# A change to a kernel

A Trainium2 kernel in raw Bass. Each change is traced through the code before it is run; then its result is given, and at the end why.

## The inputs

From the reference program:

~~~python
kernel_name = 'mk_cond_resid_d1_seqx_r4_8652c8'
_drawn_inputs = setup_inputs
def setup_inputs(seed: int=0):
    np.random.seed(seed)
    _w = jnp.asarray
    def _rec_inputs():
        import jax
        import jax.numpy as jnp
        _rk = jax.random.key(seed)
        x = 0.0001044 + 1 * jax.random.normal(jax.random.fold_in(_rk, 1), (32, 256, 256), jnp.float32)
        _lenS = 256 - jax.random.randint(jax.random.fold_in(_rk, 7), (32,), 0, max(1, 256 // 4) + 1, jnp.int32)
        _lenS2 = 256 - jax.random.randint(jax.random.fold_in(_rk, 8), (32,), 0, max(1, 256 // 4) + 1, jnp.int32)
        cond_1024 = 0.00141218 + 0.997886 * jax.random.normal(jax.random.fold_in(_rk, 11), (32, 256), jnp.float32)
        return (x, cond_1024)
    x, cond_1024 = _rec_inputs()
    def _L0_cond_setup():
        import jax, jax.numpy as jnp
        import numpy as np
        B, T, C = (64, 128, 256)
        key = jax.random.key(seed)
        ks = jax.random.split(key, 17)
        s_in = 1.0 / np.sqrt(C)
        def lin(kw, kb, fan_in):
            s = 1.0 / np.sqrt(fan_in)
            W = jax.random.uniform(kw, (C, fan_in), jnp.float32, -s, s)
            b = jax.random.uniform(kb, (C,), jnp.float32, -s, s)
            return (W, b)
        Wxz, bxz = lin(ks[0], ks[1], C)
        Whz, bhz = lin(ks[2], ks[3], C)
        Wxr, bxr = lin(ks[4], ks[5], C)
        Whr, bhr = lin(ks[6], ks[7], C)
        Wxh, bxh = lin(ks[8], ks[9], C)
        Whh, bhh = lin(ks[10], ks[11], C)
        Whq, bhq = lin(ks[12], ks[13], C)
        X = jax.random.normal(ks[14], (B, T, C), jnp.float32)
        h0 = jax.random.normal(ks[15], (B, C), jnp.float32)
        return {'X': X, 'h0': h0, 'Wxz': Wxz, 'bxz': bxz, 'Whz': Whz, 'bhz': bhz, 'Wxr': Wxr, 'bxr': bxr, 'Whr': Whr, 'bhr': bhr, 'Wxh': Wxh, 'bxh': bxh, 'Whh': Whh, 'bhh': bhh, 'Whq': Whq, 'bhq': bhq}
    _L0_cond_all = _L0_cond_setup()
    _L0_cond_in = {k: v for k, v in _L0_cond_all.items() if k in ('Wxz', 'bxz', 'Whz', 'bhz', 'Wxr', 'bxr', 'Whr', 'bhr', 'Wxh', 'bxh', 'Whh', 'bhh', 'Whq', 'bhq')}
    del _L0_cond_all
    return {'x': x, 'cond_1024': cond_1024, 'L0_cond_Wxz': _L0_cond_in['Wxz'], 'L0_cond_bxz': _L0_cond_in['bxz'], 'L0_cond_Whz': _L0_cond_in['Whz'], 'L0_cond_bhz': _L0_cond_in['bhz'], 'L0_cond_Wxr': _L0_cond_in['Wxr'], 'L0_cond_bxr': _L0_cond_in['bxr'], 'L0_cond_Whr': _L0_cond_in['Whr'], 'L0_cond_bhr': _L0_cond_in['bhr'], 'L0_cond_Wxh': _L0_cond_in['Wxh'], 'L0_cond_bxh': _L0_cond_in['bxh'], 'L0_cond_Whh': _L0_cond_in['Whh'], 'L0_cond_bhh': _L0_cond_in['bhh'], 'L0_cond_Whq': _L0_cond_in['Whq'], 'L0_cond_bhq': _L0_cond_in['bhq']}
def setup_inputs(seed=0):
    import zlib
    import numpy as np
    out = dict(_drawn_inputs(seed))
    spreads = {}
    factors = {'L0_cond_bxz': 21.65,
     'L0_cond_Whz': 3.845,
     'L0_cond_bhz': 23.279,
     'L0_cond_Wxr': 8.0,
     'L0_cond_bxr': 64.0,
     'L0_cond_Whr': 40.972,
     'L0_cond_bhr': 64.0,
     'L0_cond_bxh': 3.155,
     'L0_cond_bhh': 3.53}
    for name, (base, spread) in spreads.items():
        noise = np.random.default_rng([zlib.crc32(name.encode()), seed]).standard_normal(out[name].shape)
        drawn = base * np.exp(spread * noise) if base else spread * noise
        out[name] = jnp.asarray(drawn.astype(out[name].dtype))
    for name, factor in factors.items():
        out[name] = (out[name] * factor).astype(out[name].dtype)
    return out
~~~

## The kernel

This version passes the check below.

~~~python
import concourse.bass as bass
from concourse import mybir
from contextlib import ExitStack
B = 32
T = 256
C = 256
P = 128
K = C // P
NQ = P // B
CS = 2
NC = T // CS
W = CS * B
SLOTS = 2 * CS
NIT = NC // 2
PAD = 2
DMA = 16
R, N, Z = range(3)
WARM = 60
AHEAD = ((1, 0),)
def gru_kernel(nc, xt, xr, h0t, wx, whz, whr, whh, whq, bx, bh, bq, out):
    fp32 = mybir.dt.float32
    bf16 = mybir.dt.bfloat16
    ALU = mybir.AluOpType
    ACT = mybir.ActivationFunctionType
    ctx = ExitStack()
    with ctx:
        def sb(name, shape, dt=fp32):
            return ctx.enter_context(nc.sbuf_tensor(name, shape, dt))
        def banks(name, n):
            return ctx.enter_context(nc.psum_tensor(name, [P, n, 512], fp32))
        def sem(name):
            return ctx.enter_context(nc.semaphore(name))
        wx_sb = sb("wx_sb", [P, 3, K, C])
        whz_sb = sb("whz_sb", [P, K, C])
        whr_sb = sb("whr_sb", [P, K, C])
        whh_sb = sb("whh_sb", [P, K, C])
        whq_sb = sb("whq_sb", [P, K, C])
        bx_sb = sb("bx_sb", [P, K, 3])
        bh_sb = sb("bh_sb", [P, K, 3])
        b_sb = sb("b_sb", [P, K, 3])
        bq_sb = sb("bq_sb", [P, P])
        ones_sb = sb("ones_sb", [P, P], bf16)
        act_warm = sb("act_warm", [1, 1])
        res_seen = sb("res_seen", [1, 1])
        xt_sb = sb("xt_sb", [P, 2, K, W])
        xres_sb = sb("xres_sb", [P, 2, P])
        o_sb = sb("o_sb", [P, 2, P])
        h_sb = sb("h_sb", [P, K, SLOTS, B])
        r_sb = sb("r_sb", [P, K, B])
        rh_sb = sb("rh_sb", [P, K, B])
        z_sb = sb("z_sb", [P, K, B])
        zh_sb = sb("zh_sb", [P, K, B])
        c_sb = sb("c_sb", [P, K, B])
        u_sb = sb("u_sb", [P, K, B])
        r_ps = banks("r_ps", K)
        c_ps = banks("c_ps", K)
        z_ps = [banks(f"z_ps{p}", 1) for p in range(2)]
        y_ps = [banks(f"y_ps{p}", 1) for p in range(2)]
        s_wx = [sem(f"s_wx{gate}") for gate in (R, N, Z)]
        s_whz = sem("s_whz")
        s_whr = sem("s_whr")
        s_whh = sem("s_whh")
        s_whq = sem("s_whq")
        s_b = sem("s_b")
        s_bq = sem("s_bq")
        s_init = sem("s_init")
        s_xt = [sem(f"s_xt{p}") for p in range(2)]
        s_rows = [sem(f"s_rows{p}") for p in range(2)]
        s_ones = sem("s_ones")
        s_warm = sem("s_warm")
        s_bias = sem("s_bias")
        s_seed0 = sem("s_seed0")
        s_seed_r = sem("s_seed_r")
        s_seed_c = sem("s_seed_c")
        s_seed_z = sem("s_seed_z")
        s_seed_y = sem("s_seed_y")
        s_xt_used = sem("s_xt_used")
        s_r_ps = [sem(f"s_r_ps{o}") for o in range(K)]
        s_z_ps = sem("s_z_ps")
        s_c_ps = [sem(f"s_c_ps{o}") for o in range(K)]
        s_y_ps = sem("s_y_ps")
        s_r = [sem(f"s_r{o}") for o in range(K)]
        s_z = sem("s_z")
        s_c = [sem(f"s_c{o}") for o in range(K)]
        s_rh = [sem(f"s_rh{k}") for k in range(K)]
        s_u = [sem(f"s_u{k}") for k in range(K)]
        s_h = [sem(f"s_h{k}") for k in range(K)]
        s_zh = sem("s_zh")
        s_res = sem("s_res")
        block = ctx.enter_context(nc.Block())
        @block.sync
        def _(sp):
            sp.dma_start(xt_sb[:, 0], xt[PAD]).then_inc(s_xt[0], DMA)
            sp.dma_start(wx_sb[:, R], wx[R]).then_inc(s_wx[R], DMA)
            sp.dma_start(wx_sb[:, Z], wx[Z]).then_inc(s_wx[Z], DMA)
            sp.dma_start(whz_sb[:], whz).then_inc(s_whz, DMA)
            sp.dma_start(xt_sb[:, 1], xt[PAD + 1]).then_inc(s_xt[1], DMA)
            sp.dma_start(whq_sb[:], whq).then_inc(s_whq, DMA)
            for p in range(2):
                sp.dma_start(xres_sb[:, p], xr[p]).then_inc(s_rows[p], DMA)
            with sp.Fori(0, NIT) as i:
                for p in range(2):
                    c = i * 2 + p
                    sp.wait_ge(s_xt_used, c + 1)
                    sp.dma_start(xt_sb[:, p], xt[c + 2 + PAD]).then_inc(s_xt[p], DMA)
                    sp.wait_ge(s_res, c * CS + 2 * CS)
                    sp.dma_start(out[c], o_sb[:, p]).then_inc(s_rows[p], DMA)
                    sp.dma_start(xres_sb[:, p], xr[c + PAD]).then_inc(s_rows[p], DMA)
            for p in range(2):
                sp.wait_ge(s_res, (NC + p + 2) * CS)
                sp.dma_start(out[NC + p], o_sb[:, p]).then_inc(s_rows[p], DMA)
            for p in range(2):
                sp.wait_ge(s_xt[p], DMA * (NIT + 1))
                sp.wait_ge(s_rows[p], DMA * 2 * (NIT + 1))
        @block.scalar
        def _(act):
            act.dma_start(bx_sb[:], bx).then_inc(s_b, DMA)
            act.dma_start(bh_sb[:], bh).then_inc(s_b, DMA)
            act.dma_start(wx_sb[:, N], wx[N]).then_inc(s_wx[N], DMA)
            act.dma_start(h_sb[:, :, SLOTS - 1], h0t).then_inc(s_init, DMA)
            act.dma_start(whr_sb[:], whr).then_inc(s_whr, DMA)
            act.dma_start(whh_sb[:], whh).then_inc(s_whh, DMA)
            act.dma_start(bq_sb[:], bq).then_inc(s_bq, DMA)
            act.wait_ge(s_ones, 1)
            nc.scalar.activation(act_warm[:], ones_sb[0:1, 0:1], ACT.Sigmoid)
            def seed(ps, gate):
                return nc.scalar.copy(ps, b_sb[:, :, gate:gate + 1].to_broadcast([P, K, W]))
            def z_view(p):
                return z_ps[p][:, 0, 0:K * W].rearrange("p (o c) -> p o c", o=K)
            def seed_y(p):
                return nc.scalar.copy(y_ps[p][:, 0, 0:P], bq_sb[:])
            act.wait_ge(s_bias, 1)
            act.wait_ge(s_warm, 1)
            seed(c_ps[:, :, 0:W], N).then_inc(s_seed0, 1)
            seed(r_ps[:, :, 0:W], R).then_inc(s_seed0, 1)
            seed(z_view(0), Z).then_inc(s_seed0, 1)
            seed(c_ps[:, :, W:2 * W], N).then_inc(s_seed_c, CS)
            seed(z_view(1), Z).then_inc(s_seed_z, CS)
            act.wait_ge(s_bq, DMA)
            seed_y(1).then_inc(s_seed_y, CS)
            with act.Fori(0, NIT) as i:
                for u in range(SLOTS):
                    t = i * SLOTS + u
                    p, s = divmod(u, CS)
                    here = slice(B * u, B * u + B)
                    for o in range(K):
                        act.wait_ge(s_r_ps[o], t + 1)
                        nc.scalar.activation(r_sb[:, o], r_ps[:, o, here], ACT.Sigmoid).then_inc(s_r[o], 1)
                    if s == 0:
                        seed(r_ps[:, :, W * (1 - p):W * (1 - p) + W], R).then_inc(s_seed_r, CS)
                    act.wait_ge(s_z_ps, t + 1)
                    nc.scalar.activation(z_sb[:], z_view(p)[:, :, B * s:B * s + B], ACT.Sigmoid).then_inc(s_z, 1)
                    if s == CS - 1:
                        act.wait_ge(s_res, t + CS)
                        seed_y(p).then_inc(s_seed_y, CS)
                    for o in range(K):
                        act.wait_ge(s_c_ps[o], t + 1)
                        nc.scalar.activation(c_sb[:, o], c_ps[:, o, here], ACT.Tanh).then_inc(s_c[o], 1)
                    if s == CS - 1:
                        act.wait_ge(s_xt[p], (i + 2) * DMA)
                        for o in range(K):
                            act.wait_ge(s_c[o], t + 1)
                        seed(c_ps[:, :, W * p:W * p + W], N).then_inc(s_seed_c, CS)
                        seed(z_view(p), Z).then_inc(s_seed_z, CS)
        @block.vector
        def _(dve):
            nc.vector.memset(ones_sb[:], 1.0).then_inc(s_ones, 1)
            dve.wait_ge(s_b, 2 * DMA)
            nc.vector.tensor_tensor(b_sb[:], bx_sb[:], bh_sb[:], ALU.add).then_inc(s_bias, 1)
            dve.wait_ge(s_init, DMA)
            for k in range(K):
                nc.vector.memset(u_sb[:, k], 0.0).then_inc(s_u[k], 1)
                nc.vector.memset(h_sb[:, k, CS], 0.0).then_inc(s_h[k], 1)
            nc.vector.memset(res_seen[:], 0.0).then_inc(s_res, CS)
            def residual(p, chunk, row_dmas):
                dve.wait_ge(s_rows[p], row_dmas)
                dve.wait_ge(s_y_ps, chunk + PAD + 1)
                nc.vector.tensor_tensor(o_sb[:, p], y_ps[p][:, 0, 0:P], xres_sb[:, p], ALU.add).then_inc(s_res, CS)
            with dve.Fori(0, NIT) as i:
                for u in range(SLOTS):
                    t = i * SLOTS + u
                    p, s = divmod(u, CS)
                    old = h_sb[:, :, (u - 1) % SLOTS]
                    new = h_sb[:, :, u]
                    for k in range(K):
                        dve.wait_ge(s_h[k], t + 1)
                        dve.wait_ge(s_r[k], t + 1)
                        nc.vector.tensor_tensor(rh_sb[:, k], r_sb[:, k], old[:, k], ALU.mult).then_inc(s_rh[k], 1)
                    dve.wait_ge(s_z, t + 1)
                    nc.vector.tensor_tensor(zh_sb[:], z_sb[:], old, ALU.mult).then_inc(s_zh, 1)
                    for k in range(K):
                        dve.wait_ge(s_c[k], t + 1)
                        nc.vector.scalar_tensor_tensor(u_sb[:, k], z_sb[:, k], 1.0, c_sb[:, k],
                                                       ALU.subtract, ALU.mult, reverse0=True).then_inc(s_u[k], 1)
                    dve.wait_ge(s_zh, t + 1)
                    for k in range(K):
                        dve.wait_ge(s_u[k], t + 2)
                        nc.vector.tensor_tensor(new[:, k], zh_sb[:, k], u_sb[:, k], ALU.add).then_inc(s_h[k], 1)
                    if s == 0:
                        residual(p, i * 2 + p - PAD, i * (2 * DMA) + DMA)
            for p in range(2):
                residual(p, NC + p - PAD, NIT * (2 * DMA) + DMA)
        @block.tensor
        def _(pe):
            def mm(ps, weights, moving, start=False, **kw):
                return nc.tensor.matmul(ps, weights, moving, start=start, stop=False, skip_group_check=True, **kw)
            def columns(ps, cols, w, k, o, moving, start=False):
                for j in range(NQ):
                    last = mm(ps[B * j:B * j + B, cols], w[:, k, P * o + B * j:P * o + B * j + B], moving,
                              start=start, tile_position=(0, B * j))
                return last
            def x_piece(p, gate, piece):
                o, k = divmod(piece, K)
                if gate == Z:
                    ps, cols = z_ps[p][:, 0], slice(W * o, W * o + W)
                else:
                    ps, cols = (r_ps if gate == R else c_ps)[:, o], slice(W * p, W * p + W)
                return columns(ps, cols, wx_sb[:, gate], k, o, xt_sb[:, p, k])
            def y_piece(p, k):
                for j in range(NQ):
                    half, step = divmod(j, CS)
                    last = mm(y_ps[p][B * j:B * j + B, 0, 0:P], h_sb[:, k, CS * p + step], whq_sb[:, k, P * half:P * half + P],
                              tile_position=(0, B * j))
                return last
            def r_part(u, k, o, moving):
                return columns(r_ps[:, o], slice(B * u, B * u + B), whr_sb, k, o, moving)
            warm_banks = [ps[:, o] for ps in (r_ps, c_ps) for o in range(K)]
            warm_banks += [ps[p][:, 0] for ps in (z_ps, y_ps) for p in range(2)]
            pe.wait_ge(s_ones, 1)
            for n in range(WARM):
                warm = mm(warm_banks[n % len(warm_banks)][:, 0:P], ones_sb[:], ones_sb[:], start=True)
                if n == WARM - 2:
                    warm.then_inc(s_y_ps, 1)
            warm.then_inc(s_warm, 1)
            pe.wait_ge(s_xt[0], DMA)
            pe.wait_ge(s_seed0, 3)
            pe.wait_ge(s_seed_c, CS)
            for gate in (R, N, Z):
                pe.wait_ge(s_wx[gate], DMA)
                for piece in range(2 * K):
                    last = x_piece(0, gate, piece)
            last.then_inc(s_xt_used, 1)
            pe.wait_ge(s_whr, DMA)
            pe.wait_ge(s_init, DMA)
            for k, o in AHEAD:
                r_part(0, k, o, h_sb[:, k, SLOTS - 1])
            pe.wait_ge(s_whz, DMA)
            pe.wait_ge(s_whh, DMA)
            pe.wait_ge(s_whq, DMA)
            pe.wait_ge(s_xt[1], DMA)
            with pe.Fori(0, NIT) as i:
                for u in range(SLOTS):
                    t = i * SLOTS + u
                    p, s = divmod(u, CS)
                    q = 1 - p
                    old = h_sb[:, :, (u - 1) % SLOTS]
                    pieces = (2 * s, 2 * s + 1)
                    pe.wait_ge(s_u[1], t + 1)
                    r_part(u, 1, 0, u_sb[:, 1])
                    pe.wait_ge(s_h[0], t + 1)
                    r_part(u, 0, 0, old[:, 0]).then_inc(s_r_ps[0], 1)
                    r_part(u, 0, 1, old[:, 0])
                    pe.wait_ge(s_h[1], t + 1)
                    r_part(u, 1, 1, old[:, 1]).then_inc(s_r_ps[1], 1)
                    if s == 0:
                        pe.wait_ge(s_seed_c, t + 1)
                    x_piece(q, N, pieces[0])
                    for o in range(K):
                        for k in range(K):
                            z_mm = columns(z_ps[p][:, 0], slice(W * o + B * s, W * o + B * s + B), whz_sb, k, o, old[:, k])
                    z_mm.then_inc(s_z_ps, 1)
                    x_piece(q, N, pieces[1])
                    if s == 0:
                        pe.wait_ge(s_seed_z, t + 1)
                    x_piece(q, Z, pieces[0])
                    for k in range(K):
                        pe.wait_ge(s_rh[k], t + 1)
                        for o in range(K):
                            c_mm = columns(c_ps[:, o], slice(B * u, B * u + B), whh_sb, k, o, rh_sb[:, k])
                            if k == K - 1:
                                c_mm.then_inc(s_c_ps[o], 1)
                    x_piece(q, Z, pieces[1])
                    if s == 0:
                        pe.wait_ge(s_seed_r, t + 1)
                    for piece in pieces:
                        x_mm = x_piece(q, R, piece)
                    if s == CS - 1:
                        x_mm.then_inc(s_xt_used, 1)
                    pe.wait_ge(s_zh, t + 1)
                    for k, o in AHEAD:
                        r_part((u + 1) % SLOTS, k, o, zh_sb[:, k])
                    if s == 0:
                        pe.wait_ge(s_seed_y, t + 1)
                    y_mm = y_piece(q, s)
                    if s == CS - 1:
                        y_mm.then_inc(s_y_ps, 1)
            pe.wait_ge(s_seed_y, T + 1)
            for k in range(K):
                pe.wait_ge(s_h[k], T + 1)
            for k in range(K):
                y_mm = y_piece(1, k)
            y_mm.then_inc(s_y_ps, 1)
def kernel(x, cond_1024, L0_cond_Wxz, L0_cond_bxz, L0_cond_Whz, L0_cond_bhz, L0_cond_Wxr, L0_cond_bxr,
           L0_cond_Whr, L0_cond_bhr, L0_cond_Wxh, L0_cond_bxh, L0_cond_Whh, L0_cond_bhh, L0_cond_Whq,
           L0_cond_bhq):
    import numpy as np
    import concourse.bacc as bacc
    from concourse.bass_utils import run_bass_kernel_spmd
    def contraction_first(w):
        return np.asarray(w).T.reshape(K, P, C).transpose(1, 0, 2)
    x = np.asarray(x)
    def gate_biases(*b):
        return np.stack([np.asarray(v) for v in b]).reshape(3, K, P).transpose(2, 1, 0)
    chunks = x.transpose(2, 1, 0).reshape(K, P, NC, W).transpose(2, 1, 0, 3)
    rows = x.reshape(B, NC, CS, K, P).transpose(1, 3, 2, 0, 4).reshape(NC, P, P)
    arrays = {
        "xt": np.pad(chunks, ((PAD, PAD), (0, 0), (0, 0), (0, 0))),
        "xr": np.pad(rows, ((PAD, 0), (0, 0), (0, 0))),
        "h0t": np.asarray(cond_1024).T.reshape(K, P, B).transpose(1, 0, 2),
        "wx": np.stack([contraction_first(w) for w in (L0_cond_Wxr, L0_cond_Wxh, L0_cond_Wxz)]),
        "whz": contraction_first(L0_cond_Whz),
        "whr": contraction_first(L0_cond_Whr),
        "whh": contraction_first(L0_cond_Whh),
        "whq": contraction_first(L0_cond_Whq),
        "bx": gate_biases(L0_cond_bxr, L0_cond_bxh, L0_cond_bxz),
        "bh": gate_biases(L0_cond_bhr, L0_cond_bhh, L0_cond_bhz),
        "bq": np.repeat(np.asarray(L0_cond_bhq).reshape(K, P), CS * B, axis=0),
    }
    nc = bacc.Bacc("TRN2", target_bir_lowering=False, num_devices=1)
    args, feed = [], {}
    for name, a in arrays.items():
        a = np.ascontiguousarray(a)
        feed[f"in_{name}_dram"] = a
        args.append(nc.dram_tensor(f"in_{name}_dram", a.shape, mybir.dt.from_np(a.dtype),
                                   kind="ExternalInput").ap())
    args.append(nc.dram_tensor("out_dram", (NC + PAD, P, P), mybir.dt.float32, kind="ExternalOutput").ap())
    gru_kernel(nc, *args)
    r = run_bass_kernel_spmd(nc, [feed], core_ids=[0])
    rows = r.results[0]["out_dram"][PAD:]
    return rows.reshape(NC, K, CS, B, P).transpose(3, 0, 2, 1, 4).reshape(B, T, C)
~~~

## The check

Each version is built for the chip and then run in the instruction-level simulator with its race detector on. The run must end, and the outputs must be finite and agree with the reference within bounds. A version can fail by a data race, a semaphore race, a deadlock, NaN or inf, wrong values, a read of memory that it has not written, or a refusal by the build. The simulator fills memory that was never written with NaN and refuses most reads of bytes that still belong to an earlier tile.

## Change 1, to the kernel above

~~~diff
--- before.py
+++ after.py
@@ -46,16 +46,15 @@
         xres_sb = sb("xres_sb", [P, 2, P])
         o_sb = sb("o_sb", [P, 2, P])
         h_sb = sb("h_sb", [P, K, SLOTS, B])
-        r_sb = sb("r_sb", [P, K, B])
         rh_sb = sb("rh_sb", [P, K, B])
         z_sb = sb("z_sb", [P, K, B])
         zh_sb = sb("zh_sb", [P, K, B])
-        c_sb = sb("c_sb", [P, K, B])
         u_sb = sb("u_sb", [P, K, B])
         r_ps = banks("r_ps", K)
         c_ps = banks("c_ps", K)
-        z_ps = [banks(f"z_ps{p}", 1) for p in range(2)]
-        y_ps = [banks(f"y_ps{p}", 1) for p in range(2)]
+        z_ps = banks("z_ps", 1)
+        y_ps = banks("y_ps", 1)
+        act_ps = banks("act_ps", K)
         s_wx = [sem(f"s_wx{gate}") for gate in (R, N, Z)]
         s_whz = sem("s_whz")
         s_whr = sem("s_whr")
@@ -79,6 +78,7 @@
         s_z_ps = sem("s_z_ps")
         s_c_ps = [sem(f"s_c_ps{o}") for o in range(K)]
         s_y_ps = sem("s_y_ps")
+        s_xz_ps = sem("s_xz_ps")
         s_r = [sem(f"s_r{o}") for o in range(K)]
         s_z = sem("s_z")
         s_c = [sem(f"s_c{o}") for o in range(K)]
@@ -126,9 +126,9 @@
             def seed(ps, gate):
                 return nc.scalar.copy(ps, b_sb[:, :, gate:gate + 1].to_broadcast([P, K, W]))
             def z_view(p):
-                return z_ps[p][:, 0, 0:K * W].rearrange("p (o c) -> p o c", o=K)
+                return z_ps[:, 0, K * W * p:K * W * p + K * W].rearrange("p (o c) -> p o c", o=K)
             def seed_y(p):
-                return nc.scalar.copy(y_ps[p][:, 0, 0:P], bq_sb[:])
+                return nc.scalar.copy(y_ps[:, 0, P * p:P * p + P], bq_sb[:])
             act.wait_ge(s_bias, 1)
             act.wait_ge(s_warm, 1)
             seed(c_ps[:, :, 0:W], N).then_inc(s_seed0, 1)
@@ -145,23 +145,23 @@
                     here = slice(B * u, B * u + B)
                     for o in range(K):
                         act.wait_ge(s_r_ps[o], t + 1)
-                        nc.scalar.activation(r_sb[:, o], r_ps[:, o, here], ACT.Sigmoid).then_inc(s_r[o], 1)
+                        nc.scalar.activation(act_ps[:, o, 0:B], r_ps[:, o, here], ACT.Sigmoid).then_inc(s_r[o], 1)
                     if s == 0:
                         seed(r_ps[:, :, W * (1 - p):W * (1 - p) + W], R).then_inc(s_seed_r, CS)
                     act.wait_ge(s_z_ps, t + 1)
                     nc.scalar.activation(z_sb[:], z_view(p)[:, :, B * s:B * s + B], ACT.Sigmoid).then_inc(s_z, 1)
-                    if s == CS - 1:
-                        act.wait_ge(s_res, t + CS)
-                        seed_y(p).then_inc(s_seed_y, CS)
                     for o in range(K):
                         act.wait_ge(s_c_ps[o], t + 1)
-                        nc.scalar.activation(c_sb[:, o], c_ps[:, o, here], ACT.Tanh).then_inc(s_c[o], 1)
+                        nc.scalar.activation(act_ps[:, o, B:2 * B], c_ps[:, o, here], ACT.Tanh).then_inc(s_c[o], 1)
                     if s == CS - 1:
                         act.wait_ge(s_xt[p], (i + 2) * DMA)
                         for o in range(K):
                             act.wait_ge(s_c[o], t + 1)
                         seed(c_ps[:, :, W * p:W * p + W], N).then_inc(s_seed_c, CS)
+                        act.wait_ge(s_xz_ps, t + 1)
                         seed(z_view(p), Z).then_inc(s_seed_z, CS)
+                        act.wait_ge(s_y_ps, t + 1)
+                        seed_y(p).then_inc(s_seed_y, CS)
         @block.vector
         def _(dve):
             nc.vector.memset(ones_sb[:], 1.0).then_inc(s_ones, 1)
@@ -172,10 +172,10 @@
                 nc.vector.memset(u_sb[:, k], 0.0).then_inc(s_u[k], 1)
                 nc.vector.memset(h_sb[:, k, CS], 0.0).then_inc(s_h[k], 1)
             nc.vector.memset(res_seen[:], 0.0).then_inc(s_res, CS)
-            def residual(p, chunk, row_dmas):
+            def residual(p, y_count, row_dmas):
                 dve.wait_ge(s_rows[p], row_dmas)
-                dve.wait_ge(s_y_ps, chunk + PAD + 1)
-                nc.vector.tensor_tensor(o_sb[:, p], y_ps[p][:, 0, 0:P], xres_sb[:, p], ALU.add).then_inc(s_res, CS)
+                dve.wait_ge(s_y_ps, y_count)
+                nc.vector.tensor_tensor(o_sb[:, p], y_ps[:, 0, P * p:P * p + P], xres_sb[:, p], ALU.add).then_inc(s_res, CS)
             with dve.Fori(0, NIT) as i:
                 for u in range(SLOTS):
                     t = i * SLOTS + u
@@ -183,23 +183,22 @@
                     old = h_sb[:, :, (u - 1) % SLOTS]
                     new = h_sb[:, :, u]
                     for k in range(K):
-                        dve.wait_ge(s_h[k], t + 1)
                         dve.wait_ge(s_r[k], t + 1)
-                        nc.vector.tensor_tensor(rh_sb[:, k], r_sb[:, k], old[:, k], ALU.mult).then_inc(s_rh[k], 1)
+                        nc.vector.tensor_tensor(rh_sb[:, k], act_ps[:, k, 0:B], old[:, k], ALU.mult).then_inc(s_rh[k], 1)
                     dve.wait_ge(s_z, t + 1)
                     nc.vector.tensor_tensor(zh_sb[:], z_sb[:], old, ALU.mult).then_inc(s_zh, 1)
                     for k in range(K):
                         dve.wait_ge(s_c[k], t + 1)
-                        nc.vector.scalar_tensor_tensor(u_sb[:, k], z_sb[:, k], 1.0, c_sb[:, k],
+                        nc.vector.scalar_tensor_tensor(u_sb[:, k], z_sb[:, k], 1.0, act_ps[:, k, B:2 * B],
                                                        ALU.subtract, ALU.mult, reverse0=True).then_inc(s_u[k], 1)
                     dve.wait_ge(s_zh, t + 1)
                     for k in range(K):
                         dve.wait_ge(s_u[k], t + 2)
                         nc.vector.tensor_tensor(new[:, k], zh_sb[:, k], u_sb[:, k], ALU.add).then_inc(s_h[k], 1)
                     if s == 0:
-                        residual(p, i * 2 + p - PAD, i * (2 * DMA) + DMA)
+                        residual(p, t + 1, i * (2 * DMA) + DMA)
             for p in range(2):
-                residual(p, NC + p - PAD, NIT * (2 * DMA) + DMA)
+                residual(p, T + CS * p, NIT * (2 * DMA) + DMA)
         @block.tensor
         def _(pe):
             def mm(ps, weights, moving, start=False, **kw):
@@ -212,29 +211,29 @@
             def x_piece(p, gate, piece):
                 o, k = divmod(piece, K)
                 if gate == Z:
-                    ps, cols = z_ps[p][:, 0], slice(W * o, W * o + W)
+                    ps, cols = z_ps[:, 0], slice(K * W * p + W * o, K * W * p + W * o + W)
                 else:
                     ps, cols = (r_ps if gate == R else c_ps)[:, o], slice(W * p, W * p + W)
                 return columns(ps, cols, wx_sb[:, gate], k, o, xt_sb[:, p, k])
             def y_piece(p, k):
                 for j in range(NQ):
                     half, step = divmod(j, CS)
-                    last = mm(y_ps[p][B * j:B * j + B, 0, 0:P], h_sb[:, k, CS * p + step], whq_sb[:, k, P * half:P * half + P],
+                    last = mm(y_ps[B * j:B * j + B, 0, P * p:P * p + P], h_sb[:, k, CS * p + step], whq_sb[:, k, P * half:P * half + P],
                               tile_position=(0, B * j))
                 return last
             def r_part(u, k, o, moving):
                 return columns(r_ps[:, o], slice(B * u, B * u + B), whr_sb, k, o, moving)
             warm_banks = [ps[:, o] for ps in (r_ps, c_ps) for o in range(K)]
-            warm_banks += [ps[p][:, 0] for ps in (z_ps, y_ps) for p in range(2)]
+            warm_banks += [ps[:, 0] for ps in (z_ps, y_ps)]
             pe.wait_ge(s_ones, 1)
             for n in range(WARM):
-                warm = mm(warm_banks[n % len(warm_banks)][:, 0:P], ones_sb[:], ones_sb[:], start=True)
-                if n == WARM - 2:
-                    warm.then_inc(s_y_ps, 1)
+                warm = mm(warm_banks[n % len(warm_banks)][:, P * (n // len(warm_banks) % 2):][:, 0:P], ones_sb[:], ones_sb[:],
+                          start=n < len(warm_banks))
             warm.then_inc(s_warm, 1)
             pe.wait_ge(s_xt[0], DMA)
             pe.wait_ge(s_seed0, 3)
             pe.wait_ge(s_seed_c, CS)
+            pe.wait_ge(s_seed_z, CS)
             for gate in (R, N, Z):
                 pe.wait_ge(s_wx[gate], DMA)
                 for piece in range(2 * K):
@@ -265,21 +264,29 @@
                     if s == 0:
                         pe.wait_ge(s_seed_c, t + 1)
                     x_piece(q, N, pieces[0])
+                    if s == 0:
+                        pe.wait_ge(s_seed_z, t + 1)
                     for o in range(K):
                         for k in range(K):
-                            z_mm = columns(z_ps[p][:, 0], slice(W * o + B * s, W * o + B * s + B), whz_sb, k, o, old[:, k])
+                            first_col = K * W * p + W * o + B * s
+                            z_mm = columns(z_ps[:, 0], slice(first_col, first_col + B), whz_sb, k, o, old[:, k])
                     z_mm.then_inc(s_z_ps, 1)
                     x_piece(q, N, pieces[1])
                     if s == 0:
-                        pe.wait_ge(s_seed_z, t + 1)
-                    x_piece(q, Z, pieces[0])
+                        pe.wait_ge(s_seed_y, t + 1)
+                    else:
+                        pe.wait_ge(s_res, t + CS)
+                    y_piece(q, s).then_inc(s_y_ps, 1)
                     for k in range(K):
                         pe.wait_ge(s_rh[k], t + 1)
                         for o in range(K):
                             c_mm = columns(c_ps[:, o], slice(B * u, B * u + B), whh_sb, k, o, rh_sb[:, k])
                             if k == K - 1:
                                 c_mm.then_inc(s_c_ps[o], 1)
-                    x_piece(q, Z, pieces[1])
+                    pe.wait_ge(s_z, t + 1)
+                    for piece in pieces:
+                        xz_mm = x_piece(q, Z, piece)
+                    xz_mm.then_inc(s_xz_ps, 1)
                     if s == 0:
                         pe.wait_ge(s_seed_r, t + 1)
                     for piece in pieces:
@@ -289,17 +296,12 @@
                     pe.wait_ge(s_zh, t + 1)
                     for k, o in AHEAD:
                         r_part((u + 1) % SLOTS, k, o, zh_sb[:, k])
-                    if s == 0:
-                        pe.wait_ge(s_seed_y, t + 1)
-                    y_mm = y_piece(q, s)
-                    if s == CS - 1:
-                        y_mm.then_inc(s_y_ps, 1)
             pe.wait_ge(s_seed_y, T + 1)
             for k in range(K):
                 pe.wait_ge(s_h[k], T + 1)
+            pe.wait_ge(s_res, T + 2 * CS)
             for k in range(K):
-                y_mm = y_piece(1, k)
-            y_mm.then_inc(s_y_ps, 1)
+                y_piece(1, k).then_inc(s_y_ps, 1)
 def kernel(x, cond_1024, L0_cond_Wxz, L0_cond_bxz, L0_cond_Whz, L0_cond_bhz, L0_cond_Wxr, L0_cond_bxr,
            L0_cond_Whr, L0_cond_bhr, L0_cond_Wxh, L0_cond_bxh, L0_cond_Whh, L0_cond_bhh, L0_cond_Whq,
            L0_cond_bhq):
~~~

### Trace

1. Hunks in order.
- SBUF/PSUM: `r_sb`, `c_sb` go; `z_ps`, `y_ps` become one bank each; `act_ps` takes K=2 banks.
- New semaphore `s_xz_ps`.
- `z_view`, `seed_y`: slot p becomes columns 128p..128p+127 of the shared bank.
- ACT loop: sigmoid r to `act_ps[:, o, 0:B]`, tanh to `act_ps[:, o, B:2*B]`; `seed_y` moves to the end; its `s_res` wait goes; waits on `s_xz_ps`, `s_y_ps` are added.
- `residual` takes `y_count`.
- DVE loop: `dve.wait_ge(s_h[k], t + 1)` goes; operands come from `act_ps`; counts `t + 1`, `T + CS * p`.
- PE: new columns; warm loop covers both halves with `start` on the first round only; the warm `s_y_ps` increment goes; prologue waits on `s_seed_z`.
- PE loop: `y_piece` moves earlier and increments every step; both Z pieces follow `s_z`; epilogue waits on `s_res`.

2. Space and operands. Banks: 2+2+1+1+2 = 8, the full count. ACT writes fp32 into PSUM. `tensor_tensor(rh_sb, act_ps, old)` and the `scalar_tensor_tensor` each have one PSUM input, which the Trainium skill, PSUM — Partial Sum Buffer, allows. Both `act_ps` regions are written by ACT before `s_r[k]`/`s_c[k]` release DVE.

3. Written-bits. Six warm banks. n=0..5 use `start=True` on columns 0..127 (bank bits cleared); n=6..11 write columns 128..255 without start, overwriting and setting bits. All later matmuls use columns 0..255 and accumulate onto ACT seeds with bits set. Seeds follow `s_warm`, incremented by the last matmul, and matmuls complete in order. Bits are sound.

4. Removed `s_h[k]` wait. Is DVE's read of `old[:, k]` ordered after its own write? `s_r[0]` at t+1 needs `s_r_ps[0]`, incremented after `pe.wait_ge(s_h[0], t + 1)`; `s_r_ps[1]` follows `pe.wait_ge(s_h[1], t + 1)`. The chain closes for `rh`, and `zh` comes after both `s_r` waits. At t=0, `dve.wait_ge(s_init, DMA)` covers slot 3.

5. `act_ps` bank k, ACT against DVE. Sigmoid write at t vs DVE's `u` read at t-1: `s_h[k]` ≥ t+1 implies `dve.wait_ge(s_u[k], t + 2)` of step t-1 passed, and PE waited `s_h[k]` before `s_r_ps[k]`. Tanh write at t vs `rh` read at t: `c_mm` follows `s_rh[0]` and `s_rh[1]`. DVE's `u` read waits `s_c[k]`. No overlap in either bank.

6. `z_ps` bank, PE against ACT. `s_seed_z`: 2 after the prologue, +2 at each odd t. Prologue: PE now waits both z seeds before `x_piece(0, Z)`. `z_mm` at t=0 needs ≥1; t=2 needs 3, met by the seed of t=1 (value 4); t=254 needs 255, met at 256. `z_mm` at odd t vs sigmoid of t-1: PE passed `pe.wait_ge(s_z, t)`. Sigmoid waits `s_z_ps`; X pieces wait `s_z` ≥ t+1; the seed waits `s_xz_ps` ≥ t+1, one increment per step. The seed overwriting slot p follows the sigmoid read through `s_z` → `s_xz_ps`. This bank is fully chained.

7. `y_ps` bank, counts. `s_y_ps` = t+1 after step t's `y_piece`. `s_res` = 2 initially, +2 per residual at even t. `s_seed_y` = 2, +2 at odd t.
- t=0: PE waits seed ≥1, writes slot 1, `s_y_ps`=1. DVE `residual(0, 1, 16)` reads slot 0 (warm data, finite, padding chunk); `s_res`=4.
- t=1: PE waits `s_res` ≥ 3, met at 4, writes slot 1, `s_y_ps`=2. ACT waits 2, seeds slot 0; this follows the residual through PE, replacing the removed `s_res` wait. `s_seed_y`=4.
- t=2: PE waits 3, writes slot 0, `s_y_ps`=3. DVE reads slot 1 after it. Slot 1 is complete since t=1.
- t=254 (p=1): PE writes slot 0; residual reads slot 1, `s_res` = 2+2·128 = 258. t=255: PE waits 257, writes slot 0, `s_y_ps`=256; ACT seeds slot 1.
Inside the loop the accesses form the chain PE, DVE, PE, ACT.

8. Data for the earlier `y_piece(q, s)`: it reads `h_sb[:, k=s, CS*q + step]`. At t=2 slots 0,1 hold h of t=0,1; PE waited `s_h[0]` and `s_h[1]` ≥ t+1. Overwrite: DVE writes slot u at t after `s_c`, hence after `c_mm`(t), later than the earlier `y_piece` reads in matmul order. At t=0, slot 2 is memset under `s_h`, slot 3 under `s_init`. Closed.

9. Epilogue of the `y_ps` bank. DVE runs `residual(0, T + 0 = 256, ...)`: it waits `s_rows[0]` ≥ 2064 and `s_y_ps` ≥ 256, and reads `y_ps[:, 0, 0:128]` on all partitions. ACT at t=255 runs `act.wait_ge(s_y_ps, t + 1)` = 256 and writes `y_ps[:, 0, 128:256]`. Both are released by the same count. Does anything else order them? In the loop, the residual waited for the next PE write, itself behind `s_seed_y`; here `T + CS * 0` names the write before the seed. DVE reaches this residual after `new` of t=255, which needs no signal of ACT later than `s_c`. ACT, after tanh, still waits `s_xt[1]`, seeds c, waits `s_xz_ps`, seeds z, then seeds y. `s_rows[0]` reaches 2064 through SP at c=126, gated by `s_res` ≥ 256, earlier than t=255. DVE never waits on `s_seed_y`, and ACT no longer waits on `s_res`. So an ACT write and a DVE read of one bank, same quadrants, disjoint columns, are unordered. The same page states that such a pair collides even on disjoint columns. In the passing version the two slots were separate banks.

10. Rest of the epilogue. PE waits `s_seed_y` ≥ 257 (258) and `s_res` ≥ 260, which `residual(0)` delivers; its two pieces bring `s_y_ps` to 258; `residual(1)` waits T+2 = 258. SP waits `s_res` ≥ 260 and 262. All counts are reachable.

11. Deadlock check in the loop. PE at odd t waits `s_res` ≥ t+2: the residual of t-1 needs `s_rows[p]`, whose stores need `s_res` from two residuals earlier, and SP's `s_xt_used` ≥ c+1 comes from the prologue at c=0 and from an earlier odd step after that: at t=4, `s_rows[0]` ≥ 48 comes from c=0, needing `s_xt_used` ≥ 1 and `s_res` ≥ 4, both met. ACT's `s_xt[p]` ≥ (i+2)·16 at t=1 comes from c=0 as well; at t=3 from c=1 needing `s_xt_used` ≥ 2 (t=1) and SP past `s_res` ≥ 4. PE's `s_z` wait needs only `s_z_ps` and ACT's earlier work. No cycle.

12. Semaphore steps. Waits at odd targets (3, 257) are met by single +2 increments from one engine, so each wait has one possible releaser. `s_y_ps` and `s_xz_ps` have one incrementer, in matmul completion order.

13. Weighing. Build, bits, counts and values hold, and the loop is chained on every shared bank. One fault remains: ACT's final `seed_y(1)` against DVE's epilogue `residual(0)` on the single `y_ps` bank, unordered on every schedule though the bytes differ, and close in time. Whether it is flagged depends on bank-level detection; the careful chaining elsewhere in the change suggests that bank conflicts count. The forecast is a PSUM bank conflict at the end of the run.

Verdict before the run: it fails with a data race (chance of passing: 27 in 100).

### Result

The version failed with a data race.

~~~text
PsumBankConflict: PSUM bank conflict (core 0): DVE READ(y_ps) and the earlier Activation WRITE(y_ps) both use PSUM bank 5, partitions 0-31, and nothing orders them: the earlier instruction is Activation instruction #1806 and engine DVE is only synchronized with Activation instructions through #1803.
Prior Instruction I-225 : ACT TensorCopy out=[dt.float32@y_ps_set+128:[[512, 128], [1, 128]]] in=[dt.float32@bq_sb_set:[[128, 128], [1, 128]]]  update:S[s_seed_y]+=2
Current Instruction I-330 : DVE TensorTensor out=[dt.float32@o_sb_set:[[256, 128], [1, 128]]] in=[dt.float32@y_ps_set:[[512, 128], [1, 128]], dt.float32@xres_sb_set:[[256, 128], [1, 128]]] op=AluOpType.add  update:S[s_res]+=2
~~~

## Trying a fix

Step 9 names this fault. `I-225`, writing at `y_ps_set+128`, is the last `seed_y(1)`; `I-330` is `residual(0, ...)` in the epilogue, reading columns 0 to 127 of bank 5. DVE lacks a wait on `s_seed_y`, whose value after that seed is 258.

~~~diff
--- before.py
+++ after.py
@@ -198,4 +198,5 @@
                     if s == 0:
                         residual(p, t + 1, i * (2 * DMA) + DMA)
+            dve.wait_ge(s_seed_y, T + 1)
             for p in range(2):
                 residual(p, T + CS * p, NIT * (2 * DMA) + DMA)
~~~

`s_seed_y` is 256 before the last seed and 258 after it, so a wait for 257 puts the epilogue read behind ACT's write. That seed depends on `s_y_ps` at 256, not on the epilogue residual, so no cycle arises. PE still waits for `s_res` at 260 before its final pieces, and `residual(1, ...)` waits for 258. The remaining risk is a wrong value or final-phase conflict that the early stop hid. Chance of passing: 92 in 100.

The patched version passed the check.

The run confirms that `dve.wait_ge(s_seed_y, T + 1)` cures the fault: the check passes and the final-phase conflict or wrong value named as a risk did not appear. It shows nothing of a chip, where the patched version was not run. The line adds only the needed order. It gives up the overlap of the last `seed_y(1)` with the first epilogue residual, and no part of the merge into one bank.

## Why change 1 failed

The deciding rule comes from the Trainium skill, PSUM — Partial Sum Buffer: two engines may not access one bank and quadrant at once, even on disjoint columns. Before the change each `y_ps` slot had its own bank, so this pair never met. On a chip, harm comes only if the two accesses overlap in time: a collision error or a wrong read (not run).

The trace in hindsight. Step 9 decided the case and holds. The result settles the doubt in step 13: the detector flags an unordered pair on the same bank and partitions, even on disjoint columns. The pass of the patched version, with one added wait, supports the chains of steps 5 to 8 and the counts of step 10, in the simulator only.

To carry over. When two PSUM slots are merged into one bank, check that every pair of accesses by different engines to the same quadrant of that bank is ordered, whatever their columns, and recount the epilogue separately. A wait that is covered through another engine inside the loop can name an earlier count after the last trip and leave the final access unordered.
